# A change to a kernel

A Trainium2 kernel in raw Bass. Each change is traced through the code before it is run; then its result is given, and at the end why.

## The inputs

From the reference program:

~~~python
kernel_name = 'mk_gnn_resnorm_d2_gnn_r8_989f23'
~~~

The reference program's inputs, by name, type and shape:

~~~text
x: float32 [12500, 64]
src: int32 [400000]
dst: int32 [400000]
edge_attr_64: float32 [400000, 64]
L0_gnn_W1_l: float32 [64, 64]
L0_gnn_b1_l: float32 [64]
L0_gnn_W1_r: float32 [64, 64]
L0_gnn_W2_l: float32 [64, 64]
L0_gnn_b2_l: float32 [64]
L0_gnn_W2_r: float32 [64, 64]
L1_gnn_Wq: float32 [64, 64]
L1_gnn_bq: float32 [64]
L1_gnn_Wk: float32 [64, 64]
L1_gnn_bk: float32 [64]
L1_gnn_We: float32 [64, 64]
L1_gnn_be: float32 [64]
L1_gnn_Wv: float32 [64, 64]
L1_gnn_bv: float32 [64]
~~~

## The kernel

This version passes the check below. Parts that the changes do not touch are left out, as marked.

~~~python
from contextlib import ExitStack
import numpy as np
import concourse.bass as bass
from concourse import mybir
F32 = mybir.dt.float32
BF16 = mybir.dt.bfloat16
F16 = mybir.dt.float16
I32 = mybir.dt.int32
ALU = mybir.AluOpType
ACT = mybir.ActivationFunctionType
AX = mybir.AxisListType.X
ENG = mybir.EngineType
P = 128
D = 64
HEADS = 4
HD = D // HEADS
K = 5
SLOTS = 5
SPLIT = 3
ROW = SPLIT * D
PAIRS = -(-K // 2)
CH = 7
SUBS = 5
EE_A, EE_B = 3, 2
# ... lines 25 to 31 stand in the diff
NUMBERS = 4
PARTS = ((0, 3), (3, 5))
EPS = 1e-5
def program(nc, x, edges, dst, W1l, b1, W1r, W2l, b2, W2r, Wq, bq, Wk, bk, We, be, Wv, bv, edge_attr, out):
    N = x.shape[0]
    E = dst.shape[0]
    NB = -(-N // P)
# ... lines 39 to 41 left out
    G = E // GE
    TURNS = G // SLOTS
    BIG = TURNS // SUBS
    RING = SUBS * SLOTS
    CHUNKS = NB // CH
    WIDE = TURNS // 15 * 15
    ZEROED = NB // (BIG - 1)
    GC = TURNS
    GS = G - GC
    SUM_RING = SUBS * SUM_SLOTS
    ROWS = SUBS * W
    HALF = NB // 2
    assert G * GE == E and TURNS * SLOTS == G and CHUNKS * CH == NB and TURNS <= P and REST > 0
    assert NB <= P and G * (NB - 1) < 1 << 16 and BIG * SUBS == TURNS and (EE_A + EE_B) * TURNS == G and AHEAD <= SLOTS
    assert GS == BIG * SUM_RING and 2 * HALF == NB and HALF * W <= 512 and NB * W <= 1024 and ROWS <= P and W <= P
    assert GC * NB < 1 << 16 and NB <= 1 << 7
# ... lines 58 to 61 left out
    span_dram = nc.dram_tensor("span_dram", (4, TURNS, SLOTS), I32, kind="Internal").ap()
    with ExitStack() as ctx:
        def sb(name, shape, dt):
            return ctx.enter_context(nc.sbuf_tensor(name, shape, dt))
        def psum(name, shape, dt=F32):
            return ctx.enter_context(nc.psum_tensor(name, shape, dt))
# ... lines 68 to 72 left out
        node_q = sb("node_q", [P, NB, ROW], BF16)
# ... lines 74 to 76 left out
        counted_src = sb("counted_src", [P, GC * K], I32)
        kv = sb("kv", [P, SLOTS, K, 2 * D], F32)
        kv_space = kv[:].rearrange("p u k f -> p (u k f)")
        sum_rows = kv_space[:, 0:(SLOTS + 1) * K * (D + 1)].rearrange("p (u k f) -> p u k f", u=SLOTS + 1, k=K)
        tiles_a, tiles_b = ((end - first) * EE_A for first, end in PARTS)
        sums_space = node_q[:].rearrange("p b f -> p (b f)").bitcast(F32)
        at = EE_A * 2 * PAIRS * D
        attr = sums_space[:, 0:at].rearrange("p (i f) -> p i f", i=EE_A)
        edge_space = sb("edge_space", [P, max(tiles_b, SLOTS) * K * D], F32)
        ee_out = (sums_space[:, at:at + tiles_a * K * D].rearrange("p (i f) -> p i f", i=tiles_a),
                  edge_space[:, 0:tiles_b * K * D].rearrange("p (i f) -> p i f", i=tiles_b))
        at += tiles_a * K * D
        counts = sums_space[:, at:at + NB * ROWS].rearrange("p (b r) -> p b r", b=NB)
        many = sums_space[:, at:at + NB * W]
        many16 = sums_space[:, at + NB * W:at + 3 * NB * W // 2].bitcast(F16)
        assert at + NB * ROWS <= NB * ROW // 2
        ee_in = edge_space[:, 0:SLOTS * K * D].rearrange("p (u k f) -> p u k f", u=SLOTS, k=K)
        hot = sb("hot", [P, SLOTS, K, P], BF16)
        attention_space = sb("attention_space", [P, K * P // 2 + K * D], F32)
        kqe = attention_space[:, K * P // 2:].rearrange("p (k f) -> p k f", k=K)
        attrT = sb("attrT", [P, PAIRS, P], F32)
# ... lines 98 to 105 stand in the diff
        assert (SLOTS + 1) * K * (D + 1) + K * P <= SLOTS * K * 2 * D
# ... lines 107 to 113 stand in the diff
            assert spare_at[0] <= SLOTS * K * D
            part = late[:, spare_at[0] - count:spare_at[0]]
            return part if dt == F32 else part.bitcast(dt)
        place, pair, offset, beyond = (spare(SUBS * K) for _ in range(4))
        place_i, block_i, ring_src = (spare(SUBS * K, I32) for _ in range(3))
        outside = spare(2 * K).rearrange("p (m k) -> p m k", m=2)
        row_place = spare(3 * SUBS).rearrange("p (m s) -> p m s", m=3)
        row_node = spare(SUBS)
# ... lines 122 to 128 stand in the diff
        hot32_x = after_h[:, at:at + K * P].rearrange("p (k n) -> p k n", k=K)
        at += K * P
        hotT_x = after_h[:, at:at + K * P // 2].bitcast(BF16).rearrange("p (k n) -> p k n", k=K)
        at += K * P // 2
        q_block_x = after_h[:, at:at + ROW // 2].bitcast(BF16)
        at += ROW // 2
# ... lines 135 to 138 left out
        q_block = after_h[:, at:at + SLOTS * ROW // 2].bitcast(BF16).rearrange("p (u f) -> p u f", u=SLOTS)
        at += SLOTS * ROW // 2
        apart, apart_x = after_h[:, at:at + K * P], after_h[:, at + K * P:at + 2 * K * P]
        assert at + 2 * K * P <= NB * 2 * D
        squares = after_h[:, NB * D:].rearrange("p (b f) -> p b f", b=NB)
        stage = between[:, 0:CH * 2 * D].rearrange("p (i f) -> p i f", i=CH)
        stageT = between[:, CH * 2 * D:CH * 4 * D].rearrange("p (i f) -> p i f", i=CH)
        mid = between[:, CH * 4 * D:CH * 5 * D].rearrange("p (i f) -> p i f", i=CH)
        assert 2 * D == P and CH * 5 * D <= K * NB * W // 2
        total = sb("total", [P, 2, CH], F32)
        raw_queries = message[:].rearrange("p u k d -> p (u k d)")[:, 0:3 * CH * D].rearrange("p (a i f) -> p a i f", a=3, i=CH)
        assert 3 * CH <= SLOTS * K
# ... lines 151 to 155 left out
        base = sb("base", [P, NB], F32)
        opposite = sb("opposite", [P, NB], F32)
        unit = sb("unit", [P, 1], F32)
        assert 10 * D <= CH * 2 * D
# ... lines 160 to 172 left out
        span = sb("span", [TURNS, 5, SLOTS], I32)
        dst_all = node_h[0:TURNS].rearrange("p b f -> p (b f)").bitcast(I32)[:, 0:SLOTS * GE].rearrange(
# ... lines 175 to 177 left out
        at = 3 * (G + 1)
        irow = later[:, at:at + 4 * G].bitcast(I32).rearrange("p (m g) -> p m g", m=4)
        at += 4 * G
        before = later[:, at:at + G + 1].bitcast(I32)
        at += G + 1
        srow_s = later[:, at:at + 3 * (GS + 1)].rearrange("p (m g) -> p m g", m=3)
        at += 3 * (GS + 1)
        before_s = later[:, at:at + GS + 1].bitcast(I32)
        at += GS + 1
        crow = later[:, at:at + 8 * (GC + 1)].rearrange("p (m g) -> p m g", m=8)
        at += 8 * (GC + 1)
        crow_i = later[:, at:at + 2 * GC].bitcast(I32).rearrange("p (m g) -> p m g", m=2)
        at += 2 * GC
        window_row = later[:, at:at + 2 * GC].rearrange("p (m g) -> p m g", m=2)
        assert at + 2 * GC <= NB * 2 * D
        table = sb("table", [1, G + QUERIES + 8], I32)
        tables = attention_space[0:1].bitcast(I32)
        sum_table, counted_table = tables[:, 0:GS + 8], tables[:, GS + 8:GS + 8 + SUBS + GC]
        assert GS + 8 + SUBS + GC <= K * P // 2 + K * D
# ... lines 197 to 200 left out
        ps_q = psum("ps_q", [P, 512])
        ps_kv = psum("ps_kv", [P, 1024])
        ps_query = (ps_q, ps_kv[:, 512:1024], ps_e, ps_kv[:, 0:512], ps_sum)
        ps_node = [bank[:, K * D:(K + 1) * D] for bank in ps_query]
        assert len(ps_query) == SLOTS and QUERIES + 1 < SLOTS
        ps_main = [bank[:, half * (D + 1):(half + 1) * (D + 1)] for bank in (ps_sum, ps_q) for half in range(2)]
        ps_extra = ps_hot32[:, 0:D]
# ... lines 208 to 215 stand in the diff
        columns = ps_t[:, 896:1024]
        weight = ps_t[:, 0:K * HEADS]
        kq = ps_t[:, 64:64 + K * D].rearrange("p (k f) -> p k f", k=K)
        assert CH * P <= 896
        HALVES = ((0, 4), (4, CH))
        kvq_parts = [(0, 2, ps_kv[:, 0:512]), (2, 2, ps_kv[:, 512:1024]), (4, 2, ps_e[:]), (6, 1, ps_hot32[:])]
        assert sum(count for _, count, _ in kvq_parts) == CH
        def halves_of(banks):
            return [(first, end, bank[:, 0:(end - first) * P]) for (first, end), bank in zip(HALVES, banks)]
        one_banks = (halves_of((ps_t[:, 0:512], ps_sum[:])), halves_of((ps_kv[:, 0:512], ps_kv[:, 512:1024])))
        one_products = (ps_q, ps_e)
# ... lines 227 to 229 left out
        for c in range(-1, CHUNKS + 1):
            two_order += [("normed", c - 1, half) for half in range(2) if 0 <= c - 1]
            two_order += [("rows", c + 1, half) for half in range(2) if c + 1 < CHUNKS]
        def two_use(kind, c, half):
            at = two_order.index((kind, c, half))
# ... lines 235 to 255 left out
        def hold(engine):
            engine.nop(nofuse=True)
        class Pass:
            def __init__(self, name):
                self.got = [sem(f"{name}_got{u}") for u in range(SLOTS)]
                self.hot = sem(f"{name}_hot")
                self.summed = sem(f"{name}_summed")
                self.step = sem(f"{name}_step")
                self.added = sem(f"{name}_added")
                if name != "att":
                    self.x_hot, self.x_summed, self.x_added = (sem(f"{name}_x_{n}") for n in ("hot", "summed", "added"))
                    self.pair_hot, self.counted, self.copied = (sem(f"{name}_{n}") for n in ("pair_hot", "counted", "copied"))
                    self.rows, self.row_hot, self.row_summed = (sem(f"{name}_{n}") for n in ("rows", "row_hot", "row_summed"))
                    self.o_got, self.o_hot, self.o_summed, self.o_added, self.o_step = (
                        sem(f"{name}_o_{n}") for n in ("got", "hot", "summed", "added", "step"))
# ... lines 271 to 294 left out
        class Extra:
            def __init__(self):
                self.apart, self.hot_c = sem("x_apart"), sem("x_hot_c")
                self.query = sem("x_query")
                self.hot32, self.summed, self.added = sem("x_hot32"), sem("x_summed"), sem("x_added")
# ... lines 300 to 311 left out
        def counted_words(engine, turn, n):
            _, words = nc.values_load_multi_w_load_instructions(
                counted_table[0:1, bass.ds(turn + SUBS, n)],
                engines=[engine], min_val=0, max_val=2**31 - 1,
                skip_runtime_bounds_check_because="any word is one of the table's, which are not negative")
            return [((w >> 15) & 127, (w >> 8) & 127, (w >> 1) & 127, w & 1) for w in words]
        def sum_words(engine, turn, ahead, n):
            _, words = nc.values_load_multi_w_load_instructions(
                sum_table[0:1, bass.ds(turn * SUM_SLOTS + (BEHIND + 1 - ahead), n)],
                engines=[engine], min_val=0, max_val=2**31 - 1,
                skip_runtime_bounds_check_because="any word is one of the table's, which are not negative")
            return [(w & 65535, (w >> 16) & 127, w >> 23) for w in words]
        def group_words(engine, turn, ahead, n):
            _, words = nc.values_load_multi_w_load_instructions(
                table[0:1, bass.ds(turn * SLOTS + (QUERIES + 1 - ahead), n)],
                engines=[engine], min_val=0, max_val=2**31 - 1,
                skip_runtime_bounds_check_because="any word is one of the table's, which are not negative")
            return [(w & 65535, (w >> 16) & 127, w >> 23) for w in words]
# ... lines 330 to 341 stand in the diff
            return nc.s_assert_within(
                b, 0, NB - 1, skip_runtime_bounds_check_because="blocks come from destinations below N, by the table")
        def over_features(a):
            return a.rearrange("p (i o) -> p i o", o=1).to_broadcast([P, CH, D])
        @block.sync
        def _(sp):
            first_sources = PARTS[0][1] * SUM_SLOTS
            sp.dma_start(src_ids[:, 0:first_sources, :], edges_v[:, GC:GC + first_sources, 0:K]).then_inc(ids_in, 16)
            dst_v = dst.rearrange("(q r e) -> q r e", q=TURNS, r=SLOTS)
            for first, end in ((0, WIDE), (WIDE, TURNS)):
                sp.dma_start(dst_all[first:end], dst_v[first:end]).then_inc(dst_landed, 16)
            for i, w in enumerate((W1l, W1r, W2l, W2r, Wk, Wv, Wq, We, We)):
                sp.dma_start(w_in[:, i, :], w).then_inc(w_landed, 16)
            for i, b in enumerate((bk, bv, bq)):
                sp.dma_start(wkvq[D:D + 1, i * D:(i + 1) * D], b.rearrange("(o d) -> o d", o=1)).then_inc(w_landed, 16)
            sp.dma_start(be_row[:, 0, :], be.rearrange("(o d) -> o d", o=1)).then_inc(w_landed, 16)
            for i, b in enumerate((b1, b2)):
                sp.dma_start(bias[:, i, :], b.rearrange("(o d) -> o d", o=1).to_broadcast([P, D])).then_inc(w_landed, 16)
# ... lines 360 to 368 left out
            def load_destinations(first, count):
                sp.dma_start(dst_ids[:, bass.ds(first * K, count * K)].rearrange("p (g k) -> p g k", g=count),
                             edges_v[:, bass.ds(first, count), K:2 * K]).then_inc(dst_in, 16)
            def load_edges(ring):
                load_destinations(ring * SUM_RING + GC, SUM_RING)
# ... lines 374 to 378 left out
            def feed_sums(p, phase, first_e, per):
                def refill(j, T, ring, rings, following, sources):
# ... lines 381 to 384 left out
                    for part, (_, end) in enumerate(PARTS):
                        if j + 1 == end:
                            sp.wait_ge(p.summed, (T * SUBS + end) * SUM_SLOTS + FREE)
                            if sources:
                                load_sources(part, ring, 2 * (phase * BIG + rings) + part, SUM_SLOTS, GC)
# ... lines 390 to 392 left out
                with sp.Fori(0, BIG - 2) as T:
# ... lines 394 to 398 left out
                if not phase:
                    sp.wait_ge(dst_in, 16 * 3 * BIG)
                    sp.dma_start(dst_ids[:, G * K:].rearrange("p (g k) -> p g k", g=AHEAD), edges_v[:, 0:AHEAD, K:2 * K]).then_inc(dst_in, 16)
                for T in (BIG - 2, BIG - 1):
                    for j in range(SUBS):
                        refill(j, T, (T + 1) % BIG, T + 1, T * SUBS + j + 1 < TURNS, not (phase and T == BIG - 1))
                if phase:
                    for part in range(len(PARTS)):
                        load_sources(part, 0, 2 * (2 * BIG) + part, SLOTS, 0)
            def feed_attention(p):
                sp.wait_ge(d_kvq.stored, 16 * CHUNKS)
                def load_ids(g, u):
                    sp.dma_start(edge_ids[:, u, :], dst[bass.ds(g * GE, GE)].rearrange("(o e) -> o e", o=1).to_broadcast([P, GE])).then_inc(p.ids[u], 16)
# ... lines 412 to 428 left out
                sp.wait_ge(ee_stored, 16 * 2 * BIG * len(PARTS) + 16)
# ... lines 430 to 464 left out
        def _(pool):
# ... lines 466 to 479 left out
            def gather(p, through, phase, table_rows, into, width):
# ... lines 481 to 492 left out
                def ring(T, first_slots_free, slots):
                    for j in range(SUBS):
                        for part, (first, _) in enumerate(PARTS):
                            if j == first:
                                pool.wait_ge(ids_in, T * (16 * len(PARTS)) + 16 * (phase * BIG * len(PARTS) + part + 1))
                        for u in range(slots):
# ... lines 499 to 508 left out
                            for k in range(K):
                                row_gather(into[:, at % SLOTS, k, 0:width], src_ids[:, at, k:k + 1], p.got[at % SLOTS])
                if phase == 2:
                    with pool.Fori(0, BIG) as T:
                        ring(T, False, SLOTS)
                elif phase:
                    with pool.Fori(0, BIG) as T:
                        ring(T, False, SUM_SLOTS)
                else:
                    ring(0, True, SUM_SLOTS)
                    with pool.Fori(1, BIG) as T:
                        ring(T, False, SUM_SLOTS)
# ... lines 521 to 536 left out
            gather(sum_x, sum_x.summed, 0, x, sum_rows, D)
            pool.wait_ge(d_one.stored, 16 * CHUNKS)
            gather(sum_h, sum_h.summed, 1, h_rows, sum_rows, D)
# ... lines 540 to 549 left out
        def _(pe):
# ... lines 551 to 560 left out
            nc.tensor.matmul(ps_e[:, 0:2 * GC], srow[:, 0, 0:P], window_row.rearrange("p m g -> p (m g)"), start=True, stop=True).then_inc(windows_spread, 1)
            def sum_group(to, one_hots, u, done):
                for k in range(K):
                    mm = nc.tensor.matmul(to[:, 0:D + 1], one_hots[:, k, :], sum_rows[:, u, k, :],
                                          start=(k == 0), stop=(k == K - 1))
                mm.then_inc(done, 1)
# ... lines 567 to 572 left out
            def edge_products(e):
                pe.wait_ge(ee_copied, e + 2)
                nc.tensor.matmul(ps_e[:, 0:PAIRS * P], ones16[:], be_parts[:].rearrange("p i d -> p (i d)"), start=True, stop=False)
                for pair in range(PAIRS):
                    mm = nc.tensor.matmul(ps_e[:, pair * P:(pair + 1) * P], attrT[:, pair, :], we2[:],
                                          start=False, stop=(pair == PAIRS - 1))
                mm.then_inc(ee_made, 1)
            def sum_pairs(p, phase, first_e, per, nodes, width, rows_there, there):
                assert per < SUM_SLOTS
                def count_tile(T, s, k):
                    i = T * (SUBS * K) + (s * K + k)
# ... lines 584 to 590 stand in the diff
                                              start=(k == 0), stop=(k == K - 1))
                    mm.then_inc(p.counted, 1)
                def count_rows(T, first, end):
                    if first == 0:
                        pe.wait_ge(p.copied, T * SUBS + SUBS + 1)
                        pe.wait_ge(rows_there, there)
                    for b in range(first, end):
                        mm = nc.tensor.matmul(ps_rows[:, 0:width], counts[:, b, :], nodes[:, b, D:D + width],
# ... lines 599 to 609 stand in the diff
                    with pe.If(some):
                        pe.wait_ge(p.o_got, skipped * (16 * K) + 16 * K)
                        hold(pe)
                        with pe.Fori(0, NB) as b:
                            n = skipped * NB + b
                            pe.wait_ge(p.o_added, n + 1)
                            pe.wait_ge(p.o_hot, n + 1)
                            hold(pe)
                            sum_group(ps_further, sum_hot_x, SLOTS, p.o_summed)
                with pe.Fori(0, BIG) as T:
                    for j in range(SUBS):
                        t = T * SUBS + j
                        words = sum_words(ENG.PE, t, 0, SUM_SLOTS)
                        for u in range(SUM_SLOTS):
                            at = j * SUM_SLOTS + u
                            before, first, more = words[u]
                            g = t * SUM_SLOTS + u
                            pe.wait_ge(p.got[at % SLOTS], (T * (SUM_RING // SLOTS) + at // SLOTS) * (16 * K) + 16 * K)
# ... lines 628 to 633 stand in the diff
                                count_rows(T, *blocks_at[at])
                            with pe.If(more):
                                with pe.Fori(0, more) as i:
                                    n = before + i
                                    pe.wait_ge(p.x_added, n + 1)
                                    pe.wait_ge(p.x_hot, n + 1)
                                    hold(pe)
                                    sum_group(ps_further, sum_hot_x, at % SLOTS, p.x_summed)
                            if at in beyond_at:
                                sum_beyond(T, beyond_at[at])
                            if u in made_at[per]:
                                edge_products(t * per + (first_e + made_at[per].index(u)))
# ... lines 646 to 654 stand in the diff
                tp.then_inc(done, 1)
            def layer_one(d):
                def turn(c):
                    pe.wait_ge(d.meant, c + 1)
                    for half, (first, end, bank) in enumerate(one_banks[c % 2]):
# ... lines 660 to 662 left out
                def multiply(c):
                    to = one_products[c % 2]
# ... lines 665 to 667 left out
                    for i in range(CH):
                        mm = nc.tensor.matmul(to[:, i * D:(i + 1) * D], turned_rows[c % 2][:, i, :], w1[:], start=True, stop=True)
                    mm.then_inc(d.product, 1)
# ... lines 671 to 675 left out
            def layer_two(d, kvq):
                def turn(kind, c):
                    if kind == "rows":
# ... lines 679 to 681 left out
                    for half, (first, end) in enumerate(HALVES):
# ... lines 683 to 685 left out
                        if kind == "rows":
# ... lines 687 to 689 left out
                def multiply(c):
                    pe.wait_ge(d.copied, two_use("rows", c, 1)[0] + 1)
                    if c > 0:
                        pe.wait_ge(d.read, c)
                    for i in range(CH):
                        mm = nc.tensor.matmul(ps_q[:, i * D:(i + 1) * D], stageT[:, i, :], w2[:], start=True, stop=True)
                    mm.then_inc(d.product, 1)
                def keys_values_queries(c):
# ... lines 698 to 702 left out
                    for first, count, to in kvq_parts:
                        for i in range(count):
                            mm = nc.tensor.matmul(to[:, i * 3 * D:(i + 1) * 3 * D], stage[0:D + 1, first + i, :], wkvq[:],
                                                  start=True, stop=True)
                    mm.then_inc(kvq.product, 1)
                turn("rows", 0)
                for c in range(CHUNKS):
# ... lines 710 to 712 left out
                    if c + 1 < CHUNKS:
                        turn("rows", c + 1)
# ... lines 715 to 718 left out
            def query_rows(to, turned, block_rows):
                for k in range(K):
                    for s in range(SPLIT):
                        mm = nc.tensor.matmul(to[:, k * D:(k + 1) * D], turned[:, k, :], block_rows[:, s * D:(s + 1) * D],
                                              start=False, stop=False)
                return mm
            def queries(p, x, g, u, word):
# ... lines 726 to 734 left out
            def sum_messages(to, one_hots, messages):
                for k in range(K):
                    mm = nc.tensor.matmul(to, one_hots[:, k, :], messages[:, k, :], start=(k == 0), stop=(k == K - 1))
                return mm
            def extra_sums(x, word, u):
                before, first, more = word
                with pe.If(more):
                    with pe.Fori(0, more) as j:
                        pe.wait_ge(x.hot32, before + j + 1)
                        sum_messages(ps_extra, hot32_x, message[:, u]).then_inc(x.summed, 1)
            def attend(p, x):
                def turn(t, last):
                    words = group_words(ENG.PE, t, 1, SLOTS + QUERIES + 1)
# ... lines 748 to 756 left out
                words = group_words(ENG.PE, 0, 0, QUERIES)
# ... lines 758 to 764 left out
                sum_messages(ps_node[QUERIES], hot32[:, SLOTS - 1], message[:, SLOTS - 1]).then_inc(p.summed, 1)
# ... lines 766 to 774 left out
        def _(act):
# ... lines 776 to 796 left out
            def layer_two(d, kvq):
# ... lines 798 to 805 left out
                def keys_and_values(c):
                    act.wait_ge(kvq.product, c + 1)
                    for first, count, part in kvq_parts:
                        nc.scalar.copy(node_h[:, c * CH + first:c * CH + first + count, :],
                                       part[:, 0:count * 3 * D].rearrange("p (i f) -> p i f", i=count)[:, :, 0:2 * D]).then_inc(kvq.ready, 1)
# ... lines 811 to 823 left out
            def edge_tiles(p, first_e, per, parts_before):
                def copy_counts(T, s):
                    if s == 0:
                        act.wait_ge(p.rows, T + 1)
# ... lines 828 to 839 left out
                with act.Fori(0, BIG) as T:
                    for part, (first, end) in enumerate(PARTS):
                        for j in range(first, end):
                            for u in range(SUM_SLOTS):
# ... lines 844 to 847 left out
                                if u in made_at[per]:
                                    made = made_at[per].index(u)
# ... lines 850 to 866 left out
            def block_edges(apart, into, ids, b, done, count, ready):
                nc.scalar.activation(apart, ids, ACT.Square, bias=opposite[:, bass.ds(b, 1)]).then_inc(done, 1)
                act.wait_ge(done, count)
# ... lines 870 to 887 left out
            def weights(t, last):
                words = group_words(ENG.Activation, t, -(QUERIES + 1), SLOTS)
# ... lines 890 to 899 left out
            words = group_words(ENG.Activation, 0, 0, QUERIES + 1)
# ... lines 901 to 912 left out
        def _(dve):
            v = nc.vector
            class Steps:
                def __init__(self, s, base=0):
                    self.s, self.base, self.n = s, base, 0
                def link(self, ins):
                    ins.then_inc(self.s, 1)
                    self.n += 1
                    dve.wait_ge(self.s, self.base + self.n)
            st = Steps(setup)
            v.engine_nop().then_inc(att.scored, 1)
            v.engine_nop().then_inc(ee_stored, 16)
            for s in (ee_copied, ee_made, sum_x.x_added, sum_h.x_added):
                v.engine_nop().then_inc(s, 1)
            v.engine_nop().then_inc(extra.added, 1)
            v.engine_nop().then_inc(extra.query, 1)
            for p in (sum_x, sum_h):
                for _ in range(FREE):
                    v.engine_nop().then_inc(p.summed, 1)
                for _ in range(K):
                    v.engine_nop().then_inc(p.counted, 1)
                for one in (p.copied, p.rows, p.o_added):
                    v.engine_nop().then_inc(one, 1)
            for _ in range(SLOTS - 1):
                v.engine_nop().then_inc(att.message, 1)
# ... lines 938 to 976 left out
            v.engine_nop().then_inc(w_ready, 1)
# ... lines 978 to 990 left out
            v.tensor_copy(window_row[:, 0, :], irow[:, 2, 0:GC]).then_inc(windows_ready, 1)
            st.link(v.tensor_copy(srow_s[:, 1, 0:GS], irow[:, 0, GC:G]))
            st.link(v.tensor_tensor_scan(srow_s[:, 2, 1:GS + 1], srow[:, 0, 0:GS], srow_s[:, 1, 0:GS], 0.0, ALU.mult, ALU.add))
            st.link(v.tensor_copy(before_s, srow_s[:, 2, :]))
            v.tensor_copy(sum_table[:, GS + BEHIND + 1:GS + BEHIND + 2], before_s[:, GS:GS + 1])
            v.tensor_tensor(sum_table[:, BEHIND + 1:GS + BEHIND + 1], before_s[:, 0:GS], irow[:, 1, GC:G], ALU.bitwise_or)
            st.link(v.tensor_single_scalar(crow_i[:, 1, :], irow[:, 2, 0:GC], 7, ALU.arith_shift_right))
            v.tensor_copy(crow[:, 2, 0:GC], crow_i[:, 1, :])
            st.link(v.tensor_copy(crow[:, 0, 0:GC], irow[:, 3, 0:GC]))
            v.tensor_scalar(crow[:, 3, 0:GC], crow[:, 2, 0:GC], 1.0, float(NB - 1), ALU.add, ALU.min)
            st.link(v.tensor_tensor_scan(crow[:, 1, 1:GC + 1], srow[:, 0, 0:GC], crow[:, 0, 0:GC], 0.0, ALU.mult, ALU.add))
            st.link(v.scalar_tensor_tensor(crow[:, 4, 0:GC], crow[:, 1, 0:GC], float(1 << 15), crow[:, 0, 0:GC], ALU.mult, ALU.add))
            st.link(v.scalar_tensor_tensor(crow[:, 5, 0:GC], crow[:, 3, 0:GC], float(1 << 8), crow[:, 4, 0:GC], ALU.mult, ALU.add))
            st.link(v.scalar_tensor_tensor(crow[:, 6, 0:GC], crow[:, 2, 0:GC], 2.0, crow[:, 5, 0:GC], ALU.mult, ALU.add))
            v.tensor_copy(counted_table[:, SUBS:SUBS + GC], crow[:, 6, 0:GC])
            dve.wait_ge(windows_spread, 1)
            v.memset(window[:, :, 0:SUBS], 0.0)
            v.tensor_copy(window[:, :, SUBS:], ps_e[:, 0:2 * GC].rearrange("p (m g) -> p m g", m=2)).then_inc(table_ready, 1)
# ... lines 1009 to 1016 left out
            def one_hot(g, b, into):
                return v.scalar_tensor_tensor(into, dst_ids[:, bass.ds(g * K, K)].rearrange("p (k o) -> p k o", o=1).to_broadcast([P, K, P]),
                                              base[:, bass.ds(b, 1)], columns.rearrange("p (o n) -> p o n", o=1).to_broadcast([P, K, P]),
                                              ALU.subtract, ALU.is_equal)
            def add_rows(b, sums, nodes, count_edges):
                if count_edges:
                    v.tensor_tensor(degree[:, bass.ds(b, 1)], degree[:, bass.ds(b, 1)], sums[:, D:D + 1], ALU.add)
                return v.tensor_tensor(nodes[:, bass.ds(b, 1), 0:D], nodes[:, bass.ds(b, 1), 0:D],
                                       sums[:, 0:D].rearrange("p (o f) -> p o f", o=1), ALU.add)
            def sum_one_hots(g, b, into, ready):
                v.scalar_tensor_tensor(into, dst_ids[:, bass.ds((g + GC) * K, K)].rearrange("p (k o) -> p k o", o=1).to_broadcast([P, K, P]),
                                       base[:, bass.ds(b, 1)], sum_columns.rearrange("p (o n) -> p o n", o=1).to_broadcast([P, K, P]),
                                       ALU.subtract, ALU.is_equal).then_inc(ready, 1)
            def ring_numbers(p, T):
                s = Steps(p.number, T * NUMBERS)
                edges = bass.ds(T * (SUBS * K), SUBS * K)
                assert NUMBERS == 4
                first = window[:, 0, bass.ds(T * SUBS + SUBS, SUBS)].rearrange("p (s o) -> p s o", o=1).to_broadcast([P, SUBS, K])
# ... lines 1035 to 1044 left out
                hold(dve)
            def row_nodes(p, T, s):
                s.link(v.tensor_tensor(row_node, row_place[:, 0, :], window[:, 1, bass.ds(T * SUBS, SUBS)], ALU.add))
            def pair_hots(p, T, s, k):
                dve.wait_ge(p.counted, T * (SUBS * K) + (s * K + k + 1))
                at = s * K + k
                v.tensor_scalar(place_hot[:, k, :], sum_columns, place[:, at:at + 1], None, ALU.is_equal)
                v.tensor_scalar(pair_hot[:, k, :], numbers, pair[:, at:at + 1], None, ALU.is_equal).then_inc(p.pair_hot, 1)
            def beyond_window(p, T, s, nodes, count_edges):
                skipped, _, _, some = counted_words(ENG.DVE, T * SUBS + s, 1)[0]
                with dve.If(some):
# ... lines 1056 to 1059 left out
                    hold(dve)
                    with dve.Fori(0, NB) as b:
                        n = skipped * NB + b
                        v.scalar_tensor_tensor(sum_hot_x, outside[:, 1, :].rearrange("p (k o) -> p k o", o=1).to_broadcast([P, K, P]),
                                               base[:, bass.ds(b, 1)], sum_columns.rearrange("p (o n) -> p o n", o=1).to_broadcast([P, K, P]),
                                               ALU.subtract, ALU.is_equal).then_inc(p.o_hot, 1)
                        dve.wait_ge(p.o_summed, n + 1)
# ... lines 1067 to 1088 stand in the diff
                with dve.If(more):
                    with dve.Fori(0, more) as j:
                        n = before + j
                        b = block_at(first + j + 1)
                        sum_one_hots(g, b, sum_hot_x, p.x_hot)
                        dve.wait_ge(p.x_summed, n + 1)
                        add_rows(b, ps_further, nodes, count_edges).then_inc(p.x_added, 1)
                        dve.wait_ge(p.x_added, n + 2)
                        hold(dve)
            def add_two(p, words, at, n, nodes, count_edges):
                add_rows(block_at(words[0][1]), ps_main[at % 4], nodes, count_edges).then_inc(p.added, 1)
                dve.wait_ge(p.added, n)
                return add_rows(block_at(words[1][1]), ps_main[at % 4 + 1], nodes, count_edges)
            def sum_ring(p, T, nodes, count_edges):
                ring_numbers(p, T)
                for j in range(SUBS):
                    t = T * SUBS + j
                    words = sum_words(ENG.DVE, t, BEHIND + 1, SUM_SLOTS + 2 * BEHIND + 1)
# ... lines 1107 to 1133 stand in the diff
                for g, word in enumerate(sum_words(ENG.DVE, 0, 0, BEHIND)):
                    sum_one_hots(g, block_at(word[1]), sum_hot[g], p.hot)
                if destinations_follow:
                    attention_table()
                    with dve.Fori(0, BIG - 1) as T:
                        dve.wait_ge(dst_in, T * (16 * 3) + 16 * 6)
                        hold(dve)
                        v.tensor_copy(node_h[:, bass.ds(T * ZEROED, ZEROED), 0:D], zero[:].rearrange("p (b f) -> p b f", b=1).to_broadcast([P, ZEROED, D]))
                        sum_ring(p, T, nodes, count_edges)
                    v.memset(node_h[:, (BIG - 1) * ZEROED:NB, 0:D], 0.0)
                    dve.wait_ge(dst_in, 16 * 3 * BIG + 16)
                    sum_ring(p, BIG - 1, nodes, count_edges)
# ... lines 1146 to 1159 stand in the diff
            def centre(c, d):
                z = node_x[:, c * CH:(c + 1) * CH, D:2 * D]
                v.tensor_reduce(total[:, c % 2], z, AX, ALU.add).then_inc(d.totalled, 1)
                dve.wait_ge(d.totalled, c + 1)
                v.scalar_tensor_tensor(z, over_features(total[:, c % 2]), -1.0 / D, z, ALU.mult, ALU.add).then_inc(d.centred, 1)
# ... lines 1165 to 1183 left out
            for c in range(CHUNKS):
                h = node_h[:, c * CH:(c + 1) * CH, D:2 * D]
                dve.wait_ge(d_one.product, c + 1)
                v.tensor_tensor(h, products_in(one_products[c % 2]), bias[:, 0:1, :].to_broadcast([P, CH, D]), ALU.add).then_inc(d_one.read, 1)
# ... lines 1188 to 1190 left out
            st.link(v.tensor_tensor(xs, xs, bias[:, 1:2, :].to_broadcast([P, NB, D]), ALU.add))
            sum_pairs(sum_h, node_h, False, False)
            v.memset(stage[D:D + 1, :, :], 1.0).then_inc(d_kvq.meant, 1)
            def queries(c):
                if c >= 2:
                    dve.wait_ge(split_done, c - 1)
                for i, (first, count, part) in enumerate(kvq_parts):
                    dve.wait_ge(d_kvq.ready, len(kvq_parts) * c + i + 1)
                    read = v.tensor_scalar_mul(raw_queries[:, c % 2, first:first + count, :],
                                               part[:, 0:count * 3 * D].rearrange("p (i f) -> p i f", i=count)[:, :, 2 * D:], HD ** -0.5)
# ... lines 1201 to 1203 left out
            for c in range(CHUNKS):
                z = node_x[:, c * CH:(c + 1) * CH, D:2 * D]
                dve.wait_ge(d_two.product, c + 1)
                v.tensor_tensor(z, z, products_in(ps_q), ALU.add).then_inc(d_two.read, 1)
# ... lines 1208 to 1219 left out
            hold(dve)
# ... lines 1221 to 1229 left out
            def weigh(u, g):
                dve.wait_ge(p.weight, g + 1)
                v.tensor_tensor(
                    message[:, u].rearrange("p k (h f) -> p k h f", h=HEADS),
                    kv[:, u, :, D:2 * D].rearrange("p k (h f) -> p k h f", h=HEADS),
                    weight.rearrange("p (k h o) -> p k h o", k=K, o=1).to_broadcast([P, K, HEADS, HD]), ALU.mult).then_inc(p.message, 1)
            def add_sums(b, sums):
                nodes = node_x[:, bass.ds(block_at(b), 1), D:2 * D]
                return v.tensor_tensor(nodes, nodes, sums.rearrange("p (o f) -> p o f", o=1), ALU.add)
            def extra_sums(word, g):
                before, first, more = word
                with dve.If(more):
                    with dve.Fori(0, more) as j:
                        n = before + j
                        b = block_at(first + j + 1)
                        one_hot(nc.s_assert_within(g, 0, G - 1, skip_runtime_bounds_check_because="the table's first words are 0"), b, hot32_x).then_inc(x.hot32, 1)
                        dve.wait_ge(x.added, n + 1)
                        dve.wait_ge(x.summed, n + 1)
                        add_sums(b, ps_extra).then_inc(x.added, 1)
            def score_turn(t, last):
                words = group_words(ENG.DVE, t, QUERIES + 1, QUERIES + 1 + SLOTS + 1)
                for u in range(SLOTS):
# ... lines 1252 to 1262 left out
                    dve.wait_ge(x.added, words[u + QUERIES][0] + 1)
# ... lines 1264 to 1270 left out
            words = group_words(ENG.DVE, TURNS, QUERIES + 1, QUERIES + 2)
            dve.wait_ge(p.message, G + SLOTS)
            dve.wait_ge(x.added, words[QUERIES][0] + 1)
            dve.wait_ge(p.summed, 1)
            for i in range(QUERIES + 1):
                add_sums(words[i][1], ps_node[i]).then_inc(p.added, 1)
                dve.wait_ge(p.added, i + 1)
            extra_sums(words[QUERIES], G - 1)
            dve.wait_ge(x.added, words[QUERIES + 1][0] + 1)
# ... lines 1280 to 1289 left out
def kernel(**inputs):
# ... lines 1291 to 1301 left out
    for n, a in arrays.items():
        a = np.ascontiguousarray(a)
        feeds[f"in_{n}"] = a
        args.append(nc.dram_tensor(f"in_{n}", a.shape, mybir.dt.from_np(a.dtype), kind="ExternalInput").ap())
    shape = tuple(np.asarray(inputs["x"]).shape)
    args.append(nc.dram_tensor("out_0", shape, F32, kind="ExternalOutput").ap())
# ... lines 1308 to 1310 left out
~~~

## The check

Each version is built for the chip and then run in the instruction-level simulator with its race detector on. The run must end, and the outputs must be finite and agree with the reference within bounds. A version can fail by a data race, a semaphore race, a deadlock, NaN or inf, wrong values, a read of memory that it has not written, or a refusal by the build. The simulator fills memory that was never written with NaN and refuses most reads of bytes that still belong to an earlier tile.

## Change 1, to the kernel above

~~~diff
--- before.py
+++ after.py
@@ -25,7 +25,7 @@
 AHEAD = 2
 SUM_SLOTS = SLOTS - 1
 BEHIND = 2
-WINDOWS_SUMMED, WINDOWS_READ = 2, 4
+WINDOW_HOTS, WINDOWS_SUMMED = 1, (3, 7)
 FREE = SLOTS - 1
 QUERIES = 3
 W = 10
@@ -98,8 +98,8 @@
         score = sb("score", [P, K * HEADS], F32)
         clipped = sb("clipped", [P, K * HEADS], F32)
         message = sb("message", [P, SLOTS, K, D], F32)
-        def as_hots(tile, first):
-            return tile[:, first:first + K * P].rearrange("p (k n) -> p k n", k=K)
+        def as_hots(tile, first, count=K):
+            return tile[:, first:first + count * P].rearrange("p (k n) -> p k n", k=count)
         early, late = hot[:].rearrange("p u k n -> p (u k n)").bitcast(F32), message[:].rearrange("p u k d -> p (u k d)")
         sum_hot = (as_hots(early, 0), as_hots(early, K * P), as_hots(late, 0), as_hots(late, K * P))
         sum_hot_x = as_hots(kv_space, (SLOTS + 1) * K * (D + 1))
@@ -107,7 +107,6 @@
         place_hot = early[:, 2 * K * P:].bitcast(BF16).rearrange("p (k n) -> p k n", k=K)
         between = sb("between", [P, K * NB * W // 2], F32)
         pair_hot = between[:].bitcast(BF16).rearrange("p (k n) -> p k n", k=K)
-        row_hots = (as_hots(between, 0), as_hots(between, K * P))
         spare_at = [2 * K * P]
         def spare(count, dt=F32):
             spare_at[0] += count
@@ -122,7 +121,10 @@
         rows = spare(D + 1)
         at = EE_A * 2 * PAIRS * D + tiles_a * K * D + NB * ROWS
         window = sums_space[:, at:at + 2 * (SUBS + GC)].rearrange("p (m g) -> p m g", m=2)
-        assert at + 2 * (SUBS + GC) <= NB * ROW // 2
+        at += 2 * (SUBS + GC)
+        kv_at = (SLOTS + 1) * K * (D + 1) + K * P
+        row_hots = ((0, as_hots(kv_space, kv_at, SUBS - 1)), (SUBS - 1, as_hots(sums_space, at, 1)))
+        assert at + P <= NB * ROW // 2 and kv_at + (SUBS - 1) * P <= SLOTS * K * 2 * D and SUBS == K
         after_h = node_h[:].rearrange("p b f -> p (b f)")
         hot32 = after_h[:, 0:SLOTS * K * P].rearrange("p (u k n) -> p u k n", u=SLOTS, k=K)
         at = SLOTS * K * P
@@ -208,8 +210,9 @@
         ps_further = ps_hot32[:, 0:D + 1]
         ps_rows = ps_kv[0:ROWS, 0:D + 1]
         ps_counts = (ps_kv[:, 0:HALF * W], ps_kv[:, 512:512 + HALF * W])
-        ps_windows = (ps_kv[:, 0:SUBS * (D + 1)].rearrange("p (s f) -> p s f", s=SUBS),
-                      ps_kv[:, 512:512 + SUBS * (D + 1)].rearrange("p (s f) -> p s f", s=SUBS))
+        at = 2 * (D + 1)
+        ps_windows = ps_q[:, at:at + SUBS * (D + 1)].rearrange("p (s f) -> p s f", s=SUBS)
+        assert at + SUBS * (D + 1) <= 512
         numbers = ps_t[:, 512:1024].bitcast(F16)[:, 0:NB * W]
         sum_columns = numbers[:, 0:P]
         assert W * NB >= P
@@ -330,12 +333,12 @@
         tiles_at = {}
         for s in range(SUBS):
             for k in range(K):
-                tiles_at.setdefault(2 * s + WINDOWS_READ + (1 if k < 2 else 2), []).append((s, k))
-        copied_at = {2 * s + WINDOWS_READ + 3: s for s in range(SUBS)}
+                tiles_at.setdefault(2 * s + (2 if k < 2 else 3), []).append((s, k))
+        copied_at = {2 * s + 4: s for s in range(SUBS)}
         turned_at = {EE_A: (0, 1, 2), EE_B: (0, 2)}
         made_at = {EE_A: (1, 2, 3), EE_B: (2, 3)}
         beyond_at = {3 * s + SLOTS: s for s in range(SUBS)}
-        first_rows = 2 * SUBS + WINDOWS_READ + 2
+        first_rows = 2 * SUBS + 3
         spread = SUM_RING - first_rows
         blocks_at = {first_rows + i: (i * NB // spread, (i + 1) * NB // spread) for i in range(spread)}
         def block_at(b):
@@ -584,7 +587,7 @@
                     if k == 0:
                         pe.wait_ge(p.copied, T * SUBS + s + 1)
                         if s == 0:
-                            pe.wait_ge(p.step, T * (2 * SUBS) + 2 * SUBS)
+                            pe.wait_ge(p.row_hot, T * 2 + 1)
                     pe.wait_ge(p.pair_hot, i + 1)
                     for half, bank in enumerate(ps_counts):
                         mm = nc.tensor.matmul(bank, place_hot[:, k, :], pair_hot[:, k, half * HALF * W:(half + 1) * HALF * W],
@@ -599,11 +602,11 @@
                                               start=(b == 0), stop=(b == NB - 1))
                     if end == NB:
                         mm.then_inc(p.rows, 1)
-                def sum_windows(T):
-                    pe.wait_ge(p.row_hot, T + 1)
-                    for to, one_hots in zip(ps_windows, row_hots):
-                        for s in range(SUBS):
-                            mm = nc.tensor.matmul(to[:, s, 0:width], one_hots[0:ROWS, s, :], rows[0:ROWS, 0:width], start=True, stop=True)
+                def sum_windows(T, which):
+                    pe.wait_ge(p.row_hot, T * 2 + which + 1)
+                    for first, one_hots in row_hots:
+                        for s in range(one_hots.shape[1]):
+                            mm = nc.tensor.matmul(ps_windows[:, first + s, 0:width], one_hots[0:ROWS, s, :], rows[0:ROWS, 0:width], start=True, stop=True)
                     mm.then_inc(p.row_summed, 1)
                 def sum_beyond(T, s):
                     skipped, _, _, some = counted_words(ENG.PE, T * SUBS + s, 1)[0]
@@ -628,6 +631,8 @@
                             pe.wait_ge(p.hot, g + (1 if at % 2 else 2))
                             hold(pe)
                             sum_group(ps_main[at % 4], sum_hot[at % 4], at % SLOTS, p.summed)
+                            if at in WINDOWS_SUMMED:
+                                sum_windows(T, WINDOWS_SUMMED.index(at))
                             for s, k in tiles_at.get(at, []):
                                 count_tile(T, s, k)
                             if at in blocks_at:
@@ -646,9 +651,8 @@
                             if u in turned_at[per]:
                                 i = turned_at[per].index(u)
                                 turn_attr(i, t * per + (first_e + i), t * 16 + 16 * (phase * TURNS + 1))
-                            if at == WINDOWS_SUMMED:
-                                sum_windows(T)
-                sum_windows(BIG)
+                for which in range(2):
+                    sum_windows(BIG, which)
             def turn_blocks(nodes, c, first, end, bank, done, columns_of=slice(None)):
                 for i in range(first, end):
                     tp = nc.tensor.transpose(bank[:, (i - first) * P:(i - first + 1) * P], nodes[:, c * CH + i, columns_of], ident[:])
@@ -1067,22 +1071,27 @@
                         add_rows(b, ps_further, nodes, count_edges).then_inc(p.o_added, 1)
                         dve.wait_ge(p.o_added, n + 2)
                         hold(dve)
-            def window_hots(p, T, count_edges):
+            def copy_rows(p, T, count_edges):
                 width = D + 1 if count_edges else D
                 dve.wait_ge(p.rows, T + 1)
                 v.tensor_copy(rows[0:ROWS, 0:width], ps_rows[:, 0:width])
-                for i, one_hots in enumerate(row_hots):
-                    made = v.scalar_tensor_tensor(one_hots[0:ROWS], row_node[0:ROWS].rearrange("p (k o) -> p k o", o=1).to_broadcast([ROWS, SUBS, P]),
-                                                  base[0:ROWS, i:i + 1], sum_columns[0:ROWS].rearrange("p (o n) -> p o n", o=1).to_broadcast([ROWS, SUBS, P]),
+            def window_hots(p, which):
+                for first, one_hots in row_hots:
+                    count = one_hots.shape[1]
+                    made = v.scalar_tensor_tensor(one_hots[0:ROWS], row_node[0:ROWS, first:first + count].rearrange("p (k o) -> p k o", o=1).to_broadcast([ROWS, count, P]),
+                                                  base[0:ROWS, 1 - which:2 - which], sum_columns[0:ROWS].rearrange("p (o n) -> p o n", o=1).to_broadcast([ROWS, count, P]),
                                                   ALU.subtract, ALU.is_equal)
                 made.then_inc(p.row_hot, 1)
-            def add_windows(p, T, nodes, count_edges):
+            def add_windows(p, T, which, last_add, nodes, count_edges):
                 words = counted_words(ENG.DVE, T * SUBS - SUBS, SUBS)
-                dve.wait_ge(p.row_summed, T + 1)
-                s = Steps(p.step, T * (2 * SUBS))
-                for sums, which in zip(ps_windows, (2, 1)):
-                    for i in range(SUBS):
-                        s.link(add_rows(block_at(words[i][which]), sums[:, i, :], nodes, count_edges))
+                s = Steps(p.step, T * (2 * SUBS + 2) + which * (SUBS + 1))
+                s.link(last_add)
+                dve.wait_ge(p.row_summed, T * 2 + which + 1)
+                hold(dve)
+                for i in range(SUBS):
+                    s.link(add_rows(block_at(words[i][1 + which]), ps_windows[:, i, :], nodes, count_edges))
+                if which == 0:
+                    window_hots(p, 1)
                 hold(dve)
             def further(p, word, g, nodes, count_edges):
                 before, first, more = word
@@ -1107,27 +1116,22 @@
                     for u in range(SUM_SLOTS):
                         at = j * SUM_SLOTS + u
                         g = t * SUM_SLOTS + u
-                        if at >= BEHIND:
-                            dve.wait_ge(p.summed, g + (FREE + 1 - BEHIND))
-                            hold(dve)
-                            further(p, words[u + 1], g - BEHIND, nodes, count_edges)
+                        dve.wait_ge(p.summed, g + (FREE + 1 - BEHIND))
+                        hold(dve)
+                        further(p, words[u + 1], g - BEHIND, nodes, count_edges)
                         if at - BEHIND in beyond_at:
                             beyond_window(p, T, beyond_at[at - BEHIND], nodes, count_edges)
-                        if at == WINDOWS_READ:
-                            add_windows(p, T, nodes, count_edges)
-                            hold(dve)
                         if at % 2:
                             dve.wait_ge(p.hot, g + 1)
-                            add_two(p, words[u:u + 2], at - 3, T * (SUM_RING // 2) + at // 2 + 1, nodes, count_edges)
+                            added = add_two(p, words[u:u + 2], at - 3, T * (SUM_RING // 2) + at // 2 + 1, nodes, count_edges)
+                            if at - BEHIND in WINDOWS_SUMMED:
+                                add_windows(p, T, WINDOWS_SUMMED.index(at - BEHIND), added, nodes, count_edges)
                         sum_one_hots(g + BEHIND, block_at(words[u + 2 * BEHIND + 1][1]), sum_hot[(at + BEHIND) % 4], p.hot)
-                        if at == 0:
-                            window_hots(p, T, count_edges)
+                        if at == WINDOW_HOTS:
+                            copy_rows(p, T, count_edges)
+                            window_hots(p, 0)
                         for s, k in tiles_at.get(at + 1, []):
                             pair_hots(p, T, s, k)
-                for g, word in zip(range(SUM_RING - BEHIND, SUM_RING), words[SUM_SLOTS + 1:SUM_SLOTS + BEHIND + 1]):
-                    dve.wait_ge(p.summed, T * SUM_RING + (g + FREE + 1))
-                    hold(dve)
-                    further(p, word, T * SUM_RING + g, nodes, count_edges)
             def sum_pairs(p, nodes, count_edges, destinations_follow):
                 for sums in (*ps_main[2:], ps_rows):
                     v.memset(sums, 0.0)
@@ -1146,14 +1150,21 @@
                 else:
                     with dve.Fori(0, BIG) as T:
                         sum_ring(p, T, nodes, count_edges)
+                words = sum_words(ENG.DVE, TURNS, BEHIND + 1, BEHIND + 1)
+                for i in range(BEHIND):
+                    dve.wait_ge(p.summed, GS + (FREE + 1 - BEHIND) + i)
+                    hold(dve)
+                    further(p, words[i + 1], GS + i - BEHIND, nodes, count_edges)
                 s = Steps(p.number, BIG * NUMBERS)
                 row_nodes(p, BIG, s)
-                window_hots(p, BIG, count_edges)
-                words = sum_words(ENG.DVE, TURNS, BEHIND, BEHIND)
+                hold(dve)
+                copy_rows(p, BIG, count_edges)
+                window_hots(p, 0)
                 dve.wait_ge(p.hot, GS + BEHIND)
-                add_two(p, words, 2, GS // 2 + 1, nodes, count_edges).then_inc(p.added, 1)
-                dve.wait_ge(p.added, GS // 2 + 2)
-                add_windows(p, BIG, nodes, count_edges)
+                added = add_two(p, words[1:], 2, GS // 2 + 1, nodes, count_edges)
+                for which in range(2):
+                    add_windows(p, BIG, which, added, nodes, count_edges)
+                    added = v.engine_nop()
             def mean(c, d, nodes):
                 sums = nodes[:, c * CH:(c + 1) * CH, 0:D]
                 v.tensor_tensor(sums, sums, over_features(degree[:, c * CH:(c + 1) * CH]), ALU.mult).then_inc(d.meant, 1)
~~~

### Trace

1. Hunks in order.
- Constants: `WINDOW_HOTS = 1`, `WINDOWS_SUMMED = (3, 7)`.
- `as_hots` takes a count.
- `row_hots` moves from `between` to `kv_space` (4 one-hots) and the tail of `sums_space` (1).
- `ps_windows` moves from the two `ps_kv` banks to one set in `ps_q`, columns 130 to 454.
- `tiles_at`, `copied_at`, `first_rows` come earlier.
- `count_tile` waits on `p.row_hot` instead of `p.step`.
- PE: `sum_windows(T, which)` after the sum groups at 3 and 7; twice after the loop.
- DVE: `copy_rows`, `window_hots(p, which)` and `add_windows` with `last_add`; `p.step` counts 12 per ring.
- `sum_ring`: `further` for every `at`, and the loop closing each ring is removed.
- `sum_pairs`: a new tail with two `further` calls, `copy_rows`, `window_hots`, `add_two`, `add_windows` twice.

2. Space. `kv_at = 6*5*65 + 640 = 2590`; four hots add 512, giving 3102 of 3200. The kept assert on `counts` and `NB*W <= 1024`, with NB a multiple of 14, leave NB = 98: 9408 floats. The sum is 1152 + 2880 + 4900 = 8932, plus `2*(5+GC)` with GC at most 128 (266), plus 128, giving 9326. It fits. `ps_windows` ends at 130 + 325 = 455 of 512, in one bank.

3. Do the two windows keep their meaning? Formerly base column 0 went with word 2 and column 1 with word 1. Now which = 0 uses `base[..., 1:2]` with `words[i][1]`, and which = 1 uses column 0 with word 2. The pairing is kept.

4. `further` at the first trips. At g = 0 the wait is `p.summed >= 0 + 3` and at g = 1 it is 4; FREE = 4 early increments meet both. With `ahead = 3`, `words[u+1]` is group g-2. In ring 0 these are pad words, which `add_two` at 1 also reads; the lines that fill the pad are left out. At the ring seam, groups 18 and 19 are treated at 0 and 1 of the next ring, and after the last ring by the tail, whose waits reach GS + 4, all sums. No group is lost.

5. `p.step`: each `add_windows` links `last_add` plus 5 adds, 6 in all. The bases are T*12 and T*12 + 6, so the count agrees. `add_two` returns an add with no increment attached, so `last_add` takes one.

6. Hots and rows. `copy_rows` at 1 waits `p.rows >= T + 1`; ring 0 has the early increment, and `ps_rows` is memset. `row_hot` becomes 2T+1 at DVE's 1 and 2T+2 inside `add_windows` at 5, after the wait for `row_summed >= 2T+1`, so PE has finished reading the first hots. Next ring's rewrite follows the wait for 2T+2 at 9. `count_tile` overwrites `ps_kv`, where `ps_rows` lies; its wait for `row_hot >= 2T+1` follows the copy on DVE's in-order queue. PE reaches that at 2, DVE gives it at 1, needing `p.rows` from PE's 19 of the previous ring: no cycle.

7. Does sharing `ps_q` with `ps_main[2]` and `[3]` break an accumulation? Group 3 or 7 ends its five matmuls before `sum_windows` starts on the same queue. Each window matmul has start and stop, so cleared bits cost nothing; group 6 begins with its own start. Closed.

8. Does DVE read `ps_q` while PE writes windows there, in the loop? At DVE's 5, `add_two(p, ..., at - 3, ...)` has index 2 and reads `ps_main[2]` and `[3]`, in `ps_q`. The wait `p.summed >= g + 3` = 8 proves only group 3, whose increment precedes `sum_windows`. The wait on `row_summed` comes after `add_two`. A suspicion stands unless another wait covers it.

9. It is covered. PE at 3 issues `sum_windows`, then `tiles_at[3]`, namely (0, 2), (0, 3), (0, 4). DVE at 4 runs `pair_hots` for `tiles_at[5]`, (1, 2) to (1, 4), waiting `p.counted >= 8, 9, 10`. Less the K = 5 early increments, that is tiles 3, 4 and 5, the ones PE issues after `sum_windows`. The Trainium skill's TensorE page states that matmuls complete in program order. So add_two at 5 follows the window writes. For which = 1, PE at 7 then counts (2, 2) to (2, 4), and DVE at 8 waits for 18, 19, 20, less 5, the same tiles, before `add_two` at 9. Closed for every T.

10. The opposite direction: DVE reads `ps_windows` at 5 while PE could start group 6 in `ps_q`. PE at 6 (even) waits `p.hot >= g + 2` = 8, which is the hot of group 7, made by `sum_one_hots(g + BEHIND, ...)` at DVE's 5, after `add_windows`. Group 10 likewise waits for 12, made at 9. Closed.

11. The tail, where there are no tiles left. PE after its loop: `for which in range(2): sum_windows(BIG, which)`, whose only wait is `pe.wait_ge(p.row_hot, T * 2 + which + 1)`, that is 2*BIG + 1. DVE order: two `further`, `row_nodes`, `copy_rows(p, BIG, ...)`, `window_hots(p, 0)`, which raises `row_hot` to 2*BIG + 1, then `dve.wait_ge(p.hot, GS + BEHIND)`, then `add_two(p, words[1:], 2, ...)`.

12. `add_two` with index 2 reads `ps_main[2]` and `ps_main[3]`, `ps_q` columns 0 to 129. What orders these reads with PE's window matmuls into `ps_q` columns 130 to 454? `p.hot` counts DVE's own one-hots, already made, so that wait passes at once. `p.added` inside `add_two` is DVE's own too. `p.row_summed` is waited for only in `add_windows`, after `add_two`. No `pair_hots` runs here, so the `p.counted` chain of step 9 is absent. In the other direction PE waits for nothing that follows `add_two`: `row_hot` rises before it.

13. How close in time? PE has finished the ring's row counts (`copy_rows` waited for `p.rows` BIG + 1) and, apart from edge work for the last slots, is free to stand at the `row_hot` wait. The increment releases five fp32 matmuls into `ps_q`, while DVE goes straight on to two or four small reads of the same bank. Partitions are all 128 on both sides, so every quadrant is shared. The Trainium skill's PSUM page says that a TensorE write and a VectorE read in one bank and quadrant at once raise `PSUM_COLLISION`, disjoint columns included, and that the guard must be by bank.

14. Was this order safe earlier? The former tail also put `window_hots` before `add_two`, but the windows then went to `ps_kv`, another tensor and bank than `ps_q`. The move to `ps_q` creates the conflict.

15. Remaining tail: `add_windows(BIG, 0)` waits for `row_summed`, reads, makes the second hots, then PE writes windows again after `row_hot` 2*BIG + 2, which follows the linked reads. Then `add_windows(BIG, 1)` waits properly. The nop as `last_add` keeps the count. Nothing else found.

16. Weighing: space, counts, values and the in-loop ordering close. One fault stays: in the tail of `sum_x`, and again of `sum_h`, PE's `sum_windows(BIG, 0)` and DVE's `add_two` use bank `ps_q` with nothing between them, and the release of one immediately precedes the other. The forecast is a PSUM bank conflict, reported as a data race. The doubt is whether the two overlap as the simulator times or counts them.

Verdict before the run: it fails with a data race (chance of passing: 17 in 100).

### Result

The version failed with a data race.

~~~text
PsumBankConflict: PSUM bank conflict (core 0): PE WRITE(ps_q) and the earlier DVE READ(ps_q) both use PSUM bank 5, partitions 0-31, and nothing orders them: the earlier instruction is DVE instruction #4024 and engine PE is only synchronized with DVE instructions through #4022.
Prior Instruction I-14884 : DVE TensorTensor out=[dt.float32@node_x1_set:R[DVE_tmp_14889][[12642, 128], [1, 64]]] in=[dt.float32@node_x1_set:R[DVE_tmp_14889][[12642, 128], [1, 64]], dt.float32@ps_q_set:[[512, 128], [1, 64]]] op=AluOpType.add  update:S[sx_added]++1
Current Instruction I-4970 :  PE Matmult wait:S[sx_row_hot]>=51 out=[dt.float32@ps_q_set+130:[[512, 128], [1, 65]]] in=[dt.float32@message_set+1485:[[1600, 50], [1, 65]], dt.float32@kv_set+2590:[[3200, 50], [1, 128]]] start_tensor_calc=True stop_tensor_calc=True tile_size=(64, 128) tile_position=(0, 0) 
~~~

## Trying a fix

Steps 11 to 13 found this: `S[sx_row_hot]>=51` is `sum_windows(BIG, 0)`, its write `ps_q_set+130` in bank 5, and DVE #4024 is a read by the tail's `add_two`, past #4022. The repair tried here is to raise `row_hot` only after those reads.

~~~diff
--- before.py
+++ after.py
@@ -1160,7 +1160,7 @@
                 hold(dve)
                 copy_rows(p, BIG, count_edges)
-                window_hots(p, 0)
                 dve.wait_ge(p.hot, GS + BEHIND)
                 added = add_two(p, words[1:], 2, GS // 2 + 1, nodes, count_edges)
+                window_hots(p, 0)
                 for which in range(2):
                     add_windows(p, BIG, which, added, nodes, count_edges)
~~~

PE's wait for `row_hot` now follows both reads of `ps_q` in DVE's queue, the same reliance on queue order as `count_tile` has on `copy_rows`. No count changes: `added` still takes its `p.step` increment in `add_windows`, and `add_two` waits for nothing that needs the window hots, so no deadlock arises. The shared helper mends both passes. What remains is a fault hidden behind this one in the tail or in `sum_h`, which seems unlikely. Chance of passing: 88 in 100.

The patched version passed the check.

The run confirms that the patched version passes in the simulator, both passes included; it was not run on a chip. The patch cures the fault and gives up the overlap of the first tail windows with `add_two`. The forecast's "both reads of `ps_q`" is short where `count_edges` is true: `add_rows` then reads its sums twice, so there are four. The reorder covers those too.

## Why change 1 failed

The columns are disjoint, but the rule in the message and on the Trainium skill's PSUM page is per bank and quadrant. Before the change, windows went to `ps_kv`, so the same tail order was safe.

A chip could be harmed: the PSUM page says overlapping accesses raise `PSUM_COLLISION` and readers mostly get wrong data. Whether these two overlap in time there is not run.

The trace in hindsight. The forecast was right, by the real cause; steps 11 to 13 decided it.

These numbers hold when recounted: 2590 and 3102 of 3200, 9326 of 9408 at NB = 98 as an upper bound with GC = 128 (the message's `>=51` gives BIG = 25, so GC = 125 and the sum is 9320), `p.counted` waits 8 to 10 and 18 to 20, `p.hot` 8 and 12, twelve `p.step` increments per ring.

Step 4 leaves the pad words to left-out lines. Step 13's "the guard must be by bank" is stricter than the rule, which is by bank and quadrant; here all quadrants are shared, so the forecast is not changed. The result settles step 16's doubt: the checker asks for ordering. The `sum_h` instance was not reached, so it is not run in the failing version. The patched version supports the in-loop closures of steps 8 to 10 for the simulator only.

To carry over. When an output moves into a PSUM bank already read or written by another engine, recheck every call site by bank and quadrant, above all the tail after the loop, where the waits that ordered the loop (here `p.counted` through `pair_hots`) no longer run.
